# A change to a kernel

A Trainium2 kernel in raw Bass. Each change is traced through the code before it is run; then its result is given, and at the end why.

## The inputs

From the reference program:

~~~python
kernel_name = 'mk_adaln_d1_jaxref_r8_b8add2'
~~~

The reference program's inputs, by name, type and shape:

~~~text
L0_attn_x: float32 [8, 512, 128]
L0_attn_W_in: float32 [256, 128]
L0_attn_conv_w: float32 [128, 3]
L0_attn_W_x: float32 [96, 128]
L0_attn_W_dt: float32 [128, 64]
L0_attn_b_dt: float32 [128]
L0_attn_A_log: float32 [128, 16]
L0_attn_D_param: float32 [128]
L0_attn_W_C: float32 [128, 16]
L0_attn_W_out: float32 [128, 128]
L0_ffn_gate_w: float32 [2, 128]
L0_ffn_w1: float32 [2, 128, 512]
L0_ffn_b1: float32 [2, 512]
L0_ffn_w2: float32 [2, 512, 128]
L0_ffn_b2: float32 [2, 128]
L0_ffn_sw1: float32 [128, 512]
L0_ffn_sb1: float32 [512]
L0_ffn_sw2: float32 [512, 128]
L0_ffn_sb2: float32 [128]
L0_c: float32 [8, 128]
L0_wmod: float32 [128, 768]
~~~

## The kernel

This version passes the check below.

~~~python
from contextlib import ExitStack
import numpy as np
import concourse.bass as bass
from concourse import mybir
FP32 = mybir.dt.float32
ALU = mybir.AluOpType
ACT = mybir.ActivationFunctionType
BATCH, T, D = 8, 512, 128
STATES, RANK, HIDDEN, EXPERTS = 16, 64, 512, 2
NETS = EXPERTS + 1
HCH = HIDDEN // 128
TILES = NETS * HCH
PAIR = 2
GROUPS = STATES // PAIR
ADDS = GROUPS - 1
LN_EPS, DT_EPS, GATE_FLOOR = 1e-5, 1e-5, 0.25
A_RING = 3
BU_RING = 4
S_RING = 4
G_RING = 3
EARLY_TILES = 5
LATE_TILES = TILES - EARLY_TILES
POOL_GROUPS = (0, 3, 6)
DVE_GROUPS = tuple(g for g in range(GROUPS) if g not in POOL_GROUPS)
COLS = {}
_at = 0
for _name, _n in (("conv", 3), ("b_dt", 1), ("a_log", STATES), ("d", 1), ("b1", TILES), ("b2", NETS),
                  ("c", BATCH), ("gate", EXPERTS)):
    COLS[_name] = (_at, _at + _n)
    _at += _n
N_COLS = _at
CHUNKS = T // 128
AHEAD = 2
X_LOADS = [(0, 1), (1, 2), (2, 4), (4, 6), (6, 8)]
XN_BANKS = 3
PE_TAPS = 2
TAPS = 3
DT_RING = 2
def adaln_kernel(nc, x, xT, cols, conv_rows, wsq, wmod, wlow, w1, w2, ident, b_dram, outT):
    ctx = ExitStack()
    with ctx:
        def sb(name, shape, dt=FP32):
            return ctx.enter_context(nc.sbuf_tensor(name, shape, dt))
        def sem(name):
            return ctx.enter_context(nc.semaphore(name))
        cols_sb = sb("cols_sb", [128, N_COLS])
        wsq_sb = sb("wsq_sb", [128, 3 * D + STATES])
        wmod_sb = sb("wmod_sb", [128, 6 * D])
        wlow_sb = sb("wlow_sb", [RANK, 4 * D])
        w1_sb = sb("w1_sb", [128, NETS, HIDDEN])
        w2_sb = sb("w2_sb", [128, NETS, HCH, D])
        ident_sb = sb("ident_sb", [128, 128])
        conv_rep = sb("conv_rep", [128, TAPS, D])
        w_taps = sb("w_taps", [128, TAPS, D])
        cen = sb("cen", [128, 128])
        mean_mat = sb("mean_mat", [128, 128])
        gate_diff = sb("gate_diff", [128, 1])
        gate_rep = sb("gate_rep", [128, 128])
        m_dt = sb("m_dt", [128, D])
        m_c = sb("m_c", [128, D])
        a_pos = sb("a_pos", [128, STATES])
        a_neg = sb("a_neg", [128, STATES])
        b2_sum = sb("b2_sum", [128, 1])
        b2_gb = sb("b2_gb", [128, BATCH])
        c_silu = sb("c_silu", [128, BATCH])
        mod = sb("mod", [128, 6, BATCH])
        g_sign = sb("g_sign", [128, 2, BATCH])
        g_size = sb("g_size", [128, 2, BATCH])
        ones_col = sb("ones_col", [128, 1])
        eps_col = sb("eps_col", [128, 1])
        def col(name, i=0, n=1):
            return cols_sb[:, COLS[name][0] + i:COLS[name][0] + i + n]
        w_xc, w_z, w_out = (wsq_sb[:, k * D:(k + 1) * D] for k in range(3))
        w_b = wsq_sb[:, 3 * D:3 * D + STATES]
        x_res = sb("x_res", [128, BATCH * T])
        xs_all = sb("xs_all", [128, BATCH * T])
        zs_all = sb("zs_all", [128, BATCH * T])
        conv_all, h1_all = xs_all, zs_all
        a_stats = sb("a_stats", [128, BATCH * CHUNKS, 6])
        a_mean = sb("a_mean", [128, BATCH * CHUNKS])
        a_diff = sb("a_diff", [128, BATCH * CHUNKS])
        a_var = sb("a_var", [128, BATCH * CHUNKS])
        a_rstd = sb("a_rstd", [128, BATCH * CHUNKS])
        half_neg = sb("half_neg", [128, BATCH * CHUNKS])
        dt_ring = sb("dt_ring", [128, DT_RING, T])
        dt_log = sb("dt_log", [128, T])
        u_two = sb("u_two", [128, 2, T])
        b_sb = sb("b_sb", [STATES, T])
        b_rep = sb("b_rep", [128, GROUPS, PAIR, T])
        bu_ring = sb("bu_ring", [128, BU_RING, PAIR, T])
        s_ring = sb("s_ring", [128, S_RING, PAIR, T])
        x_tok = s_ring[:].rearrange("p r s t -> p (r s t)").rearrange("p (b c d) -> p b c d", b=BATCH, c=CHUNKS)
        s_acc = sb("s_acc", [128, PAIR, T])
        s_sum = sb("s_sum", [128, T])
        y_sb = sb("y_sb", [128, T])
        x2_two = sb("x2_two", [128, 2, T])
        sq2 = sb("sq2", [128, T])
        rstd_sb = sb("rstd_sb", [128, T])
        x2_norm = sb("x2_norm", [128, T])
        h2 = sb("h2", [128, NETS, T])
        g_ring = sb("g_ring", [128, G_RING, T])
        net_sb = sb("net_sb", [128, T])
        out_sb = sb("out_sb", [128, T])
        bank = ctx.enter_context(nc.psum_tensor("bank", [128, 8, 512], FP32))
        prep = bank[:, 3, :]
        u_ps, var_bank, b_bank = bank[:, 3, :], bank[:, 4, :], bank[0:STATES, 5, :]
        net_out, misc = bank[:, 6, :], bank[:, 7, :]
        ld_cols, ld_wsq, ld_wmod, ld_wlow = sem("ld_cols"), sem("ld_wsq"), sem("ld_wmod"), sem("ld_wlow")
        ld_w1, ld_w2, ld_ident, ld_xT = sem("ld_w1"), sem("ld_w2"), sem("ld_ident"), sem("ld_xT")
        ld_conv, taps_set = sem("ld_conv"), sem("taps_set")
        ld_x = [sem(f"ld_x_{n}") for n in range(len(X_LOADS))]
        cen_set, consts_set, gate_sub, gate_set = sem("cen_set"), sem("consts_set"), sem("gate_sub"), sem("gate_set")
        cond_done, mod_mm, mod_step, mod_done = sem("cond_done"), sem("mod_mm"), sem("mod_step"), sem("mod_done")
        low_mm, low_done, a_exp_done, a_ready = sem("low_mm"), sem("low_done"), sem("a_exp_done"), sem("a_ready")
        stats_done, moments_done, rstd_done = sem("stats_done"), sem("moments_done"), sem("rstd_done")
        xn_done, xnt_mm, h1_done, xc_mm, z_mm = sem("xn_done"), sem("xnt_mm"), sem("h1_done"), sem("xc_mm"), sem("z_mm")
        conv_mid, conv_done, zs_done, xs_done = sem("conv_mid"), sem("conv_done"), sem("zs_done"), sem("xs_done")
        b_mm, b_copied, b_stored, dt_mm = sem("b_mm"), sem("b_copied"), sem("b_stored"), sem("dt_mm")
        b_loaded = [sem(f"b_loaded_{g}") for g in range(GROUPS)]
        dt_abs, dt_relu, dt_exp, dt_ln, dt_done = (sem("dt_abs"), sem("dt_relu"), sem("dt_exp"), sem("dt_ln"),
                                                   sem("dt_done"))
        u_done, u_copied, decay_done, scan_done = sem("u_done"), sem("u_copied"), sem("decay_done"), sem("scan_done")
        bu_dve, bu_pool, added, sum_done = sem("bu_dve"), sem("bu_pool"), sem("added"), sem("sum_done")
        last_added = sem("last_added")
        c_mm, cs_done, y_done, o_mm = sem("c_mm"), sem("cs_done"), sem("y_done"), sem("o_mm")
        attn_done, x2_done, cen2_mm, sq2_done = sem("attn_done"), sem("x2_done"), sem("cen2_mm"), sem("sq2_done")
        var2_mm, ln2_done, rstd2_done = sem("var2_mm"), sem("ln2_done"), sem("rstd2_done")
        xn2_done, h2_done, gate_mm = sem("xn2_done"), sem("h2_done"), sem("gate_mm")
        first_done, second_done = sem("first_done"), sem("second_done")
        hid_mm, hid_done, net_mm, net_scaled = sem("hid_mm"), sem("hid_done"), sem("net_mm"), sem("net_scaled")
        out_done, stored = sem("out_done"), sem("stored")
        LAST = BATCH - 1
        def seq(tile, b):
            return tile[:, b * T:(b + 1) * T]
        def hidden_bank(n):
            return bank[:, 4 + n % 2, :]
        def wait_bu(eng, i, g):
            if g in POOL_GROUPS:
                eng.wait_ge(bu_pool, len(POOL_GROUPS) * i + POOL_GROUPS.index(g) + 1)
            else:
                eng.wait_ge(bu_dve, len(DVE_GROUPS) * i + DVE_GROUPS.index(g) + 1)
        def wait_bu_slot(eng, i, g):
            before = GROUPS * i + g - BU_RING
            if before >= 0:
                eng.wait_ge(scan_done, PAIR * before + PAIR)
        block = ctx.enter_context(nc.Block())
        @block.sync
        def _(sp):
            x_v = x.rearrange("b (c p) d -> p b c d", p=128)
            def load_x(n):
                first, end = X_LOADS[n]
                sp.dma_start(x_tok[:, first:end], x_v[:, first:end]).then_inc(ld_x[n], 16)
            def store_b(p):
                sp.wait_ge(b_copied, p + 1)
                sp.dma_start(b_dram[p], b_sb[:]).then_inc(b_stored, 16)
            def spread_b(p, g):
                if g == 0:
                    sp.wait_ge(b_stored, 16 * (p + 1))
                if p > 0:
                    wait_bu(sp, p - 1, g)
                rows = b_dram[p, PAIR * g:PAIR * g + PAIR, :].partition_broadcast(128)
                sp.dma_start(b_rep[:, g], rows).then_inc(b_loaded[g], 16)
            def store_out(f):
                sp.wait_ge(out_done, f + 1)
                sp.dma_start(outT[:, f * T:(f + 1) * T], out_sb[:]).then_inc(stored, 16)
            load_x(0)
            sp.dma_start(ident_sb[:], ident).then_inc(ld_ident, 16)
            load_x(1)
            sp.dma_start(wsq_sb[:], wsq).then_inc(ld_wsq, 16)
            sp.dma_start(conv_rep[:], conv_rows.partition_broadcast(128)).then_inc(ld_conv, 16)
            load_x(2)
            sp.dma_start(wlow_sb[:], wlow).then_inc(ld_wlow, 16)
            load_x(3)
            load_x(4)
            sp.dma_start(w1_sb[:], w1).then_inc(ld_w1, 16)
            sp.dma_start(w2_sb[:], w2).then_inc(ld_w2, 16)
            sp.dma_start(x_res[:], xT).then_inc(ld_xT, 16)
            store_b(0)
            for g in range(GROUPS):
                spread_b(0, g)
            store_b(1)
            for i in range(BATCH + 2):
                for g in range(GROUPS):
                    if i + 1 < BATCH:
                        spread_b(i + 1, g)
                    if g == 4 and 0 <= i - 2:
                        store_out(i - 2)
                if i + 2 < BATCH:
                    store_b(i + 2)
            sp.wait_ge(stored, 16 * BATCH)
        @block.tensor
        def _(pe):
            def transposes(b):
                pe.wait_ge(xn_done, CHUNKS * (b + 1))
                if b >= XN_BANKS:
                    pe.wait_ge(h1_done, b - XN_BANKS + 1)
                for c in range(CHUNKS):
                    last = nc.tensor.transpose(bank[:, b % XN_BANKS, c * 128:(c + 1) * 128], x_tok[:, b, c], ident_sb[:])
                last.then_inc(xnt_mm, 1)
            def project(b):
                pe.wait_ge(h1_done, b + 1)
                out = bank[:, 4 + b % 2, :]
                if b - 2 >= PE_TAPS:
                    pe.wait_ge(conv_done, 2 * (b - 1 - PE_TAPS))
                elif b >= 2:
                    pe.wait_ge(xs_done, b - 1)
                if b >= PE_TAPS:
                    nc.tensor.matmul(out, w_xc, seq(h1_all, b), start=True, stop=True).then_inc(xc_mm, 1)
                else:
                    if b == 0:
                        pe.wait_ge(taps_set, 1)
                    h1 = seq(h1_all, b)
                    nc.tensor.matmul(out, w_taps[:, 1], h1, start=True, stop=False)
                    nc.tensor.matmul(out[:, 1:T], w_taps[:, 0], h1[:, 0:T - 1], start=False, stop=False)
                    nc.tensor.matmul(out[:, 0:T - 1], w_taps[:, 2], h1[:, 1:T], start=False, stop=True).then_inc(xc_mm, 1)
                if b >= 2:
                    pe.wait_ge(zs_done, b - 1)
                nc.tensor.matmul(bank[:, 6 + b % 2, :], w_z, seq(h1_all, b), start=True, stop=True).then_inc(z_mm, 1)
            pe.wait_ge(ld_wmod, 16)
            pe.wait_ge(cond_done, 1)
            for m in range(6):
                last = nc.tensor.matmul(prep[:, m * BATCH:(m + 1) * BATCH], wmod_sb[:, m * D:(m + 1) * D], c_silu[:],
                                        start=True, stop=True)
            last.then_inc(mod_mm, 1)
            pe.wait_ge(ld_ident, 16)
            for b in range(AHEAD):
                transposes(b)
            pe.wait_ge(ld_wlow, 16)
            nc.tensor.matmul(prep[:, D:2 * D], wlow_sb[:, 0:D], wlow_sb[:, D:2 * D], start=True, stop=True)
            nc.tensor.matmul(prep[:, 2 * D:3 * D], wlow_sb[:, 2 * D:3 * D], wlow_sb[:, 3 * D:4 * D],
                             start=True, stop=True).then_inc(low_mm, 1)
            pe.wait_ge(ld_wsq, 16)
            for b in range(BATCH):
                project(b)
                if b + AHEAD < BATCH:
                    transposes(b + AHEAD)
                if b == 1:
                    pe.wait_ge(mod_step, 1)
                    pe.wait_ge(low_done, 2)
                    pe.wait_ge(xs_done, 1)
                    nc.tensor.matmul(prep[0:STATES], w_b, seq(xs_all, 0), start=True, stop=True).then_inc(b_mm, 1)
                if b == 2:
                    pe.wait_ge(b_copied, 1)
                    nc.tensor.matmul(prep, m_dt[:], seq(xs_all, 0), start=True, stop=True).then_inc(dt_mm, 1)
            pe.wait_ge(ld_w1, 16)
            pe.wait_ge(ld_w2, 16)
            pe.wait_ge(gate_set, 1)
            pe.wait_ge(cen_set, 2)
            pe.wait_ge(conv_done, 2 * (BATCH - PE_TAPS))
            pe.wait_ge(xs_done, BATCH)
            pe.wait_ge(zs_done, BATCH)
            def b_projection(p, f):
                if f >= 0:
                    pe.wait_ge(hid_done, TILES * (f + 1))
                elif p > 1:
                    pe.wait_ge(b_copied, p)
                nc.tensor.matmul(b_bank, w_b, seq(xs_all, p), start=True, stop=True).then_inc(b_mm, 1)
            def dt_projection(p, j):
                if j >= 0:
                    pe.wait_ge(first_done, j + 1)
                elif p > 1:
                    pe.wait_ge(dt_done, p)
                nc.tensor.matmul(misc, m_dt[:], seq(xs_all, p), start=True, stop=True).then_inc(dt_mm, 1)
            def c_projection(j):
                pe.wait_ge(dt_done, min(j + 3, BATCH))
                if j >= 1:
                    pe.wait_ge(first_done, j)
                nc.tensor.matmul(misc, m_c[:], seq(xs_all, j), start=True, stop=True).then_inc(c_mm, 1)
            def out_projection(j):
                pe.wait_ge(y_done, j + 1)
                nc.tensor.matmul(misc, w_out, y_sb[:], start=True, stop=True).then_inc(o_mm, 1)
            def centre2(j):
                pe.wait_ge(x2_done, j + 1)
                nc.tensor.matmul(misc, cen[:], x2_two[:, j % 2], start=True, stop=True).then_inc(cen2_mm, 1)
            def variance2(j):
                pe.wait_ge(sq2_done, j + 1)
                if j > 0:
                    pe.wait_ge(hid_done, TILES * j - 1)
                nc.tensor.matmul(var_bank, mean_mat[:], sq2[:], start=True, stop=True).then_inc(var2_mm, 1)
            def gate(j):
                pe.wait_ge(h2_done, j + 1)
                pe.wait_ge(xn2_done, j + 1)
                nc.tensor.matmul(misc, gate_rep[:], h2[:, 0], start=True, stop=True).then_inc(gate_mm, 1)
            def hidden(b, t):
                n = TILES * b + t
                if t == 0:
                    pe.wait_ge(h2_done, b + 1)
                if t == HCH:
                    pe.wait_ge(first_done, b + 1)
                if t == 2 * HCH:
                    pe.wait_ge(second_done, b + 1)
                if n >= 2:
                    pe.wait_ge(hid_done, n - 1)
                if t == 1:
                    pe.wait_ge(b_copied, min(b + 4, BATCH))
                e, m = divmod(t, HCH)
                nc.tensor.matmul(hidden_bank(n), w1_sb[:, e, m * 128:(m + 1) * 128], h2[:, e],
                                 start=True, stop=True).then_inc(hid_mm, 1)
            def output(b, t):
                n = TILES * b + t
                if t == 0 and b > 0:
                    pe.wait_ge(net_scaled, b)
                pe.wait_ge(hid_done, n + 1)
                e, m = divmod(t, HCH)
                nc.tensor.matmul(net_out, w2_sb[:, e, m], g_ring[:, n % G_RING],
                                 start=(t == 0), stop=(t == TILES - 1)).then_inc(net_mm, 1)
            def expert_tile(b, t):
                hidden(b, t)
                if t:
                    output(b, t - 1)
                if t == TILES - 1:
                    output(b, t)
            for i in range(BATCH + 2):
                j, f = i - 1, i - 2
                mix, rest = 0 <= j < BATCH, 0 <= f
                for s in range(STATES):
                    if i == 0 and s == 1:
                        b_projection(1, f)
                        dt_projection(1, j)
                    if mix and s == 2:
                        c_projection(j)
                    if mix and s == 5:
                        out_projection(j)
                    if mix and s == 7:
                        centre2(j)
                    if mix and s == 8:
                        variance2(j)
                    if i + 2 < BATCH and s == 8:
                        b_projection(i + 2, f)
                    if rest and s < LATE_TILES:
                        expert_tile(f, EARLY_TILES + s)
                    if mix and s == 11:
                        gate(j)
                    if mix and s >= STATES - EARLY_TILES:
                        expert_tile(j, s - (STATES - EARLY_TILES))
                    if i + 2 < BATCH and s == 13:
                        dt_projection(i + 2, j)
        @block.scalar
        def _(act):
            act.dma_start(cols_sb[:], cols).then_inc(ld_cols, 16)
            act.dma_start(wmod_sb[:], wmod).then_inc(ld_wmod, 16)
            act.wait_ge(ld_cols, 16)
            nc.scalar.activation(c_silu[:], col("c", 0, BATCH), ACT.Silu).then_inc(cond_done, 1)
            def modulate(b):
                act.wait_ge(xnt_mm, b + 1)
                nc.scalar.activation(seq(h1_all, b), bank[:, b % XN_BANKS, :], ACT.Identity, bias=mod[:, 0, b:b + 1],
                                     scale=mod[:, 1, b:b + 1]).then_inc(h1_done, 1)
            def middle_tap(b):
                act.wait_ge(xc_mm, b + 1)
                nc.scalar.activation(seq(conv_all, b), bank[:, 4 + b % 2, :], ACT.Copy,
                                     scale=col("conv", 1)).then_inc(conv_mid, 1)
            def silu_z(b):
                act.wait_ge(z_mm, b + 1)
                nc.scalar.activation(seq(zs_all, b), bank[:, 6 + b % 2, :], ACT.Silu).then_inc(zs_done, 1)
            def silu_conv(b):
                act.wait_ge(conv_done, 2 * (b - PE_TAPS) + 2)
                nc.scalar.activation(seq(xs_all, b), seq(conv_all, b), ACT.Silu).then_inc(xs_done, 1)
            def silu_xc(b):
                act.wait_ge(xc_mm, b + 1)
                nc.scalar.activation(seq(xs_all, b), bank[:, 4 + b % 2, :], ACT.Silu).then_inc(xs_done, 1)
            def copy_b(p, projected):
                act.wait_ge(b_mm, p + 1)
                if p > 0:
                    act.wait_ge(b_stored, 16 * p)
                nc.scalar.activation(b_sb[:], projected, ACT.Copy).then_inc(b_copied, 1)
            def dt_absolute(p, projected):
                act.wait_ge(dt_mm, p + 1)
                if p > 0:
                    act.wait_ge(dt_done, p)
                nc.scalar.activation(dt_log[:], projected, ACT.Abs, bias=col("b_dt")).then_inc(dt_abs, 1)
            def dt_exponential(p):
                act.wait_ge(dt_abs, p + 1)
                nc.scalar.activation(dt_log[:], dt_log[:], ACT.Exp, scale=-1.0).then_inc(dt_exp, 1)
            def dt_positive(p, projected):
                act.wait_ge(dt_abs, p + 1)
                nc.scalar.activation(projected, projected, ACT.Relu, bias=col("b_dt")).then_inc(dt_relu, 1)
            def dt_logarithm(p):
                act.wait_ge(dt_exp, p + 1)
                nc.scalar.activation(dt_log[:], dt_log[:], ACT.Ln, bias=ones_col[:]).then_inc(dt_ln, 1)
            def copy_u(p):
                act.wait_ge(u_done, p + 1)
                if p > 0:
                    act.wait_ge(bu_dve, len(DVE_GROUPS) * p)
                nc.scalar.activation(u_ps, u_two[:, p % 2], ACT.Copy).then_inc(u_copied, 1)
            def decay(q):
                i, n = divmod(q, STATES)
                if n == 0:
                    act.wait_ge(dt_done, i + 1)
                if q >= A_RING:
                    act.wait_ge(scan_done, q - A_RING + 1)
                nc.scalar.activation(bank[:, q % A_RING, :], dt_ring[:, i % DT_RING], ACT.Exp,
                                     scale=a_neg[:, n:n + 1]).then_inc(decay_done, 1)
            act.wait_ge(mod_done, 1)
            for b in range(AHEAD):
                modulate(b)
            for b in range(BATCH):
                if b > PE_TAPS:
                    silu_conv(b - 1)
                if b < PE_TAPS:
                    silu_xc(b)
                else:
                    middle_tap(b)
                silu_z(b)
                if b + AHEAD < BATCH:
                    modulate(b + AHEAD)
                if b == 2:
                    copy_b(0, prep[0:STATES])
                if b == 3:
                    dt_absolute(0, prep)
                    dt_positive(0, prep)
                    act.wait_ge(consts_set, 3)
                    nc.scalar.preload_act_table_set("natural_log_exp_and_others")
                    dt_exponential(0)
                    nc.scalar.activation(a_pos[:], col("a_log", 0, STATES), ACT.Exp).then_inc(a_exp_done, 1)
                    dt_logarithm(0)
                    act.wait_ge(a_exp_done, 1)
                    nc.scalar.activation(a_neg[:], a_pos[:], ACT.Copy, scale=-1.0).then_inc(a_ready, 1)
                if b == 6:
                    copy_u(0)
            silu_conv(BATCH - 1)
            nc.scalar.preload_act_table_set("natural_log_exp_and_others")
            act.wait_ge(a_ready, 1)
            decay(0)
            decay(1)
            def square2(j):
                act.wait_ge(cen2_mm, j + 1)
                nc.scalar.activation(sq2[:], misc, ACT.Square).then_inc(sq2_done, 1)
            def rstd2(j):
                act.wait_ge(var2_mm, j + 1)
                nc.scalar.activation(var_bank, var_bank, ACT.Ln, bias=eps_col[:]).then_inc(ln2_done, 1)
                act.wait_ge(ln2_done, j + 1)
                if j > 0:
                    act.wait_ge(xn2_done, j)
                nc.scalar.activation(rstd_sb[:], var_bank, ACT.Exp, scale=-0.5).then_inc(rstd2_done, 1)
            def modulate2(j):
                act.wait_ge(xn2_done, j + 1)
                if j > 0:
                    act.wait_ge(hid_mm, TILES * (j - 1) + HCH)
                    act.wait_ge(first_done, j)
                    act.wait_ge(second_done, j)
                nc.scalar.activation(h2[:, 0], x2_norm[:], ACT.Identity, bias=mod[:, 3, j:j + 1],
                                     scale=mod[:, 4, j:j + 1]).then_inc(h2_done, 1)
            def relu(b, t):
                n = TILES * b + t
                act.wait_ge(hid_mm, n + 1)
                if n >= G_RING:
                    act.wait_ge(net_mm, n - G_RING + 1)
                nc.scalar.activation(g_ring[:, n % G_RING], hidden_bank(n), ACT.Relu,
                                     bias=col("b1", t)).then_inc(hid_done, 1)
            def scale_net(f):
                act.wait_ge(net_mm, TILES * f + TILES)
                if f > 0:
                    act.wait_ge(out_done, f)
                nc.scalar.activation(net_sb[:], net_out, ACT.Identity, bias=b2_gb[:, f:f + 1],
                                     scale=mod[:, 5, f:f + 1]).then_inc(net_scaled, 1)
            for i in range(BATCH + 2):
                j, f = i - 1, i - 2
                mix, rest = 0 <= j < BATCH, 0 <= f
                for s in range(STATES):
                    q = STATES * i + s + A_RING - 1
                    if q < STATES * BATCH:
                        decay(q)
                    if i == 0 and s == 2:
                        copy_b(1, b_bank)
                    if i == 0 and s == 3:
                        dt_absolute(1, misc)
                        dt_exponential(1)
                        dt_positive(1, misc)
                        dt_logarithm(1)
                    if rest and s < LATE_TILES:
                        relu(f, EARLY_TILES + s)
                    if mix and s == 7:
                        square2(j)
                    if rest and s == 7:
                        scale_net(f)
                    if mix and s == 9:
                        rstd2(j)
                    if mix and s == 10:
                        modulate2(j)
                    if mix and s >= STATES - EARLY_TILES:
                        relu(j, s - (STATES - EARLY_TILES))
                    if i + 2 < BATCH and s == 10:
                        copy_b(i + 2, b_bank)
                    if i + 1 < BATCH and s == 12:
                        copy_u(i + 1)
                    if i + 2 < BATCH and s == 14:
                        dt_absolute(i + 2, misc)
                    if i + 2 < BATCH and s == 15:
                        dt_exponential(i + 2)
                        dt_positive(i + 2, misc)
                    if 1 <= i and i + 1 < BATCH and s == 0:
                        dt_logarithm(i + 1)
        @block.vector
        def _(dve):
            nc.vector.memset(ones_col[:], 1.0).then_inc(consts_set, 1)
            nc.vector.memset(eps_col[:], LN_EPS).then_inc(consts_set, 1)
            nc.vector.memset(mean_mat[:], 1.0 / D).then_inc(cen_set, 1)
            nc.vector.memset(half_neg[:], -0.5).then_inc(consts_set, 1)
            dve.wait_ge(ld_ident, 16)
            nc.vector.tensor_scalar(cen[:], ident_sb[:], 1.0 / D, None, ALU.subtract).then_inc(cen_set, 1)
            def statistics(n):
                first, end = X_LOADS[n]
                dve.wait_ge(ld_x[n], 16)
                for b in range(first, end):
                    for c in range(CHUNKS):
                        last = nc.vector.bn_stats(a_stats[:, CHUNKS * b + c], x_tok[:, b, c])
                last.then_inc(stats_done, 1)
                g = slice(CHUNKS * first, CHUNKS * end)
                even, odd = a_stats[:, g, 0:3], a_stats[:, g, 3:6]
                dve.wait_ge(stats_done, n + 1)
                nc.vector.tensor_tensor(a_mean[:, g], even[:, :, 1], odd[:, :, 1], ALU.add)
                nc.vector.tensor_tensor(a_diff[:, g], even[:, :, 1], odd[:, :, 1], ALU.subtract)
                nc.vector.scalar_tensor_tensor(a_var[:, g], even[:, :, 2], D * LN_EPS, odd[:, :, 2],
                                               ALU.add, ALU.add).then_inc(moments_done, 1)
                dve.wait_ge(moments_done, 3 * n + 1)
                nc.vector.tensor_scalar(a_mean[:, g], a_mean[:, g], 0.5, None, ALU.mult)
                nc.vector.scalar_tensor_tensor(a_diff[:, g], a_diff[:, g], 0.25, a_diff[:, g],
                                               ALU.mult, ALU.mult).then_inc(moments_done, 1)
                dve.wait_ge(moments_done, 3 * n + 2)
                nc.vector.scalar_tensor_tensor(a_var[:, g], a_var[:, g], 1.0 / D, a_diff[:, g],
                                               ALU.mult, ALU.add).then_inc(moments_done, 1)
            def normalise(b):
                for n, (first, end) in enumerate(X_LOADS):
                    if first <= b < end:
                        dve.wait_ge(rstd_done, n + 1)
                for c in range(CHUNKS):
                    at = CHUNKS * b + c
                    nc.vector.tensor_scalar(x_tok[:, b, c], x_tok[:, b, c], a_mean[:, at:at + 1],
                                            a_rstd[:, at:at + 1], ALU.subtract, ALU.mult).then_inc(xn_done, 1)
            def convolve(b):
                xc, out = bank[:, 4 + b % 2, :], seq(conv_all, b)
                dve.wait_ge(conv_mid, b - PE_TAPS + 1)
                nc.vector.scalar_tensor_tensor(out[:, 1:T], xc[:, 0:T - 1], col("conv", 0), out[:, 1:T],
                                               ALU.mult, ALU.add).then_inc(conv_done, 1)
                dve.wait_ge(conv_done, 2 * (b - PE_TAPS) + 1)
                nc.vector.scalar_tensor_tensor(out[:, 0:T - 1], xc[:, 1:T], col("conv", 2), out[:, 0:T - 1],
                                               ALU.mult, ALU.add).then_inc(conv_done, 1)
            def modulation():
                dve.wait_ge(mod_mm, 1)
                dve.wait_ge(ld_cols, 16)
                mps = prep[:, 0:6 * BATCH].rearrange("p (m b) -> p m b", b=BATCH)
                nc.vector.tensor_copy(mod[:], mps).then_inc(mod_step, 1)
                nc.vector.tensor_tensor(b2_sum[:], col("b2", 0), col("b2", 1), ALU.add).then_inc(mod_step, 1)
                dve.wait_ge(mod_step, 2)
                gates, scales = mod[:, 2:6:3], mod[:, 1:5:3]
                nc.vector.tensor_scalar(scales, scales, 1.0, None, ALU.add).then_inc(mod_step, 1)
                nc.vector.tensor_scalar(g_sign[:], gates, 0.0, 2.0, ALU.is_ge, ALU.mult).then_inc(mod_step, 1)
                nc.vector.tensor_scalar(g_size[:], gates, -1.0, GATE_FLOOR, ALU.mult, ALU.max).then_inc(mod_step, 1)
                nc.vector.tensor_tensor(b2_sum[:], b2_sum[:], col("b2", 2), ALU.add).then_inc(mod_step, 1)
                dve.wait_ge(mod_step, 6)
                nc.vector.tensor_tensor(g_size[:], gates, g_size[:], ALU.max).then_inc(mod_step, 1)
                dve.wait_ge(mod_step, 7)
                nc.vector.scalar_tensor_tensor(gates, g_sign[:], -1.0, g_size[:], ALU.add, ALU.mult).then_inc(mod_step, 1)
                dve.wait_ge(mod_step, 8)
                nc.vector.tensor_scalar(b2_gb[:], mod[:, 5], b2_sum[:], None, ALU.mult).then_inc(mod_done, 1)
            def low_products():
                dve.wait_ge(low_mm, 1)
                nc.vector.tensor_copy(m_dt[:], prep[:, D:2 * D]).then_inc(low_done, 1)
                nc.vector.tensor_copy(m_c[:], prep[:, 2 * D:3 * D]).then_inc(low_done, 1)
                nc.vector.tensor_tensor(gate_diff[:], col("gate", 0), col("gate", 1), ALU.subtract).then_inc(gate_sub, 1)
                dve.wait_ge(gate_sub, 1)
                nc.vector.tensor_copy(gate_rep[:], gate_diff[:].to_broadcast([128, 128])).then_inc(gate_set, 1)
            def dt_sum(p, projected):
                dve.wait_ge(dt_ln, p + 1)
                dve.wait_ge(dt_relu, p + 1)
                if p >= DT_RING:
                    dve.wait_ge(decay_done, STATES * (p - DT_RING + 1))
                    dve.wait_ge(u_done, p - DT_RING + 1)
                nc.vector.scalar_tensor_tensor(dt_ring[:, p % DT_RING], dt_log[:], DT_EPS, projected,
                                               ALU.add, ALU.add).then_inc(dt_done, 1)
            statistics(0)
            modulation()
            statistics(1)
            normalise(0)
            statistics(2)
            normalise(1)
            low_products()
            normalise(2)
            normalise(3)
            statistics(3)
            normalise(4)
            normalise(5)
            statistics(4)
            normalise(6)
            for b in range(PE_TAPS, BATCH):
                convolve(b)
                if b == PE_TAPS:
                    normalise(7)
                    dt_sum(0, prep)
            def multiply(i, g):
                dve.wait_ge(u_copied, i + 1)
                dve.wait_ge(b_loaded[g], 16 * (i + 1))
                wait_bu_slot(dve, i, g)
                nc.vector.tensor_tensor(bu_ring[:, (GROUPS * i + g) % BU_RING], b_rep[:, g],
                                        u_ps.unsqueeze(1).to_broadcast([128, PAIR, T]), ALU.mult).then_inc(bu_dve, 1)
            def scan(i, n):
                q, g = STATES * i + n, n // PAIR
                group = GROUPS * i + g
                if n % PAIR == 0:
                    wait_bu(dve, i, g)
                    if group >= S_RING:
                        b, k = divmod(group - S_RING, GROUPS)
                        dve.wait_ge(added, ADDS * b + max(k, 1))
                dve.wait_ge(decay_done, q + 1)
                nc.vector.tensor_tensor_scan(s_ring[:, group % S_RING, n % PAIR], bank[:, q % A_RING, :],
                                             bu_ring[:, group % BU_RING, n % PAIR], 0.0,
                                             ALU.mult, ALU.add).then_inc(scan_done, 1)
            def last_sum():
                i, g = LAST, GROUPS - 1
                dve.wait_ge(scan_done, STATES * BATCH)
                dve.wait_ge(added, ADDS * i + g - 1)
                nc.vector.tensor_tensor(s_acc[:], s_acc[:], s_ring[:, (GROUPS * i + g) % S_RING],
                                        ALU.add).then_inc(last_added, 1)
                dve.wait_ge(last_added, 1)
                nc.vector.tensor_tensor(s_sum[:], s_acc[:, 0], s_acc[:, 1], ALU.add).then_inc(sum_done, 1)
            def combine(j):
                dve.wait_ge(c_mm, j + 1)
                dve.wait_ge(sum_done, j + 1)
                nc.vector.tensor_tensor(misc, misc, s_sum[:], ALU.mult).then_inc(cs_done, 1)
                dve.wait_ge(cs_done, j + 1)
                nc.vector.scalar_tensor_tensor(y_sb[:], seq(xs_all, j), col("d"), misc,
                                               ALU.mult, ALU.add).then_inc(y_done, 1)
            def residual1(j):
                dve.wait_ge(o_mm, j + 1)
                nc.vector.scalar_tensor_tensor(misc, misc, mod[:, 2, j:j + 1], seq(zs_all, j),
                                               ALU.mult, ALU.mult).then_inc(attn_done, 1)
                dve.wait_ge(attn_done, j + 1)
                if j >= 2:
                    dve.wait_ge(out_done, j - 1)
                if j == 0:
                    dve.wait_ge(ld_xT, 16)
                nc.vector.tensor_tensor(x2_two[:, j % 2], misc, seq(x_res, j), ALU.add).then_inc(x2_done, 1)
            def normalise2(j):
                dve.wait_ge(rstd2_done, j + 1)
                if j > 0:
                    dve.wait_ge(h2_done, j)
                nc.vector.tensor_tensor(x2_norm[:], misc, rstd_sb[:], ALU.mult).then_inc(xn2_done, 1)
            def mask_first(j):
                dve.wait_ge(gate_mm, j + 1)
                dve.wait_ge(h2_done, j + 1)
                if j > 0:
                    dve.wait_ge(hid_mm, TILES * (j - 1) + 2 * HCH)
                    dve.wait_ge(second_done, j)
                nc.vector.scalar_tensor_tensor(h2[:, 1], misc, 0.0, h2[:, 0], ALU.is_ge, ALU.mult).then_inc(first_done, 1)
            def last_second():
                dve.wait_ge(first_done, BATCH)
                dve.wait_ge(hid_mm, TILES * LAST)
                nc.vector.tensor_tensor(h2[:, 2], h2[:, 0], h2[:, 1], ALU.subtract).then_inc(second_done, 1)
            def last_residual():
                dve.wait_ge(net_scaled, BATCH)
                dve.wait_ge(stored, 16 * LAST)
                nc.vector.tensor_tensor(out_sb[:], net_sb[:], x2_two[:, LAST % 2], ALU.add).then_inc(out_done, 1)
            for i in range(BATCH + 2):
                j, f = i - 1, i - 2
                mix, scanning = 0 <= j < BATCH, i < BATCH
                for s in range(STATES):
                    if scanning and s == 0:
                        multiply(i, 1)
                    if scanning and s == 2:
                        multiply(i, 2)
                    if scanning and s == 5:
                        multiply(i, 4)
                    if scanning and s == 8:
                        multiply(i, 5)
                    if scanning and s == 10:
                        multiply(i, 7)
                    if scanning:
                        scan(i, s)
                    if i + 1 < BATCH and s == (5 if i == 0 else 2):
                        dt_sum(i + 1, misc)
                    if i == BATCH and s == 0:
                        last_sum()
                    if mix and s == 4:
                        combine(j)
                    if mix and s == 6:
                        residual1(j)
                    if mix and s == 10:
                        normalise2(j)
                    if mix and s == 12:
                        mask_first(j)
                        if j == LAST:
                            last_second()
            last_residual()
        @block.gpsimd
        def _(pool):
            def first_rstd(n):
                first, end = X_LOADS[n]
                g = slice(CHUNKS * first, CHUNKS * end)
                pool.wait_ge(moments_done, 3 * n + 3)
                nc.gpsimd.tensor_tensor(a_rstd[:, g], a_var[:, g], half_neg[:, g], ALU.pow).then_inc(rstd_done, 1)
            def multiply(i, g):
                pool.wait_ge(u_done, i + 1)
                pool.wait_ge(b_loaded[g], 16 * (i + 1))
                wait_bu_slot(pool, i, g)
                nc.gpsimd.tensor_tensor(bu_ring[:, (GROUPS * i + g) % BU_RING], b_rep[:, g],
                                        u_two[:, i % 2].unsqueeze(1).to_broadcast([128, PAIR, T]),
                                        ALU.mult).then_inc(bu_pool, 1)
            def make_u(p):
                pool.wait_ge(dt_done, p + 1)
                if p >= 2:
                    pool.wait_ge(u_copied, p - 1)
                    pool.wait_ge(bu_pool, len(POOL_GROUPS) * (p - 1))
                nc.gpsimd.tensor_tensor(u_two[:, p % 2], dt_ring[:, p % DT_RING], seq(xs_all, p), ALU.mult).then_inc(u_done, 1)
            def add(i, g):
                pool.wait_ge(scan_done, STATES * i + PAIR * g + PAIR)
                if g == 1:
                    if i > 0:
                        pool.wait_ge(sum_done, i)
                    first = s_ring[:, (GROUPS * i) % S_RING]
                else:
                    pool.wait_ge(added, ADDS * i + g - 1)
                    first = s_acc[:]
                nc.gpsimd.tensor_tensor(s_acc[:], first, s_ring[:, (GROUPS * i + g) % S_RING], ALU.add).then_inc(added, 1)
            def sum_pair(i):
                pool.wait_ge(added, ADDS * i + ADDS)
                if i > 0:
                    pool.wait_ge(cs_done, i)
                nc.gpsimd.tensor_tensor(s_sum[:], s_acc[:, 0], s_acc[:, 1], ALU.add).then_inc(sum_done, 1)
            def residual2(f):
                pool.wait_ge(net_scaled, f + 1)
                if f > 0:
                    pool.wait_ge(stored, 16 * f)
                nc.gpsimd.tensor_tensor(out_sb[:], net_sb[:], x2_two[:, f % 2], ALU.add).then_inc(out_done, 1)
            def mask_second(j):
                pool.wait_ge(first_done, j + 1)
                if j > 0:
                    pool.wait_ge(hid_mm, TILES * j)
                nc.gpsimd.tensor_tensor(h2[:, 2], h2[:, 0], h2[:, 1], ALU.subtract).then_inc(second_done, 1)
            pool.wait_ge(consts_set, 3)
            for n in range(len(X_LOADS)):
                first_rstd(n)
                if n == 0:
                    pool.wait_ge(ld_conv, 16)
                    pool.wait_ge(ld_wsq, 16)
                    nc.gpsimd.tensor_tensor(w_taps[:], conv_rep[:], w_xc.unsqueeze(1).to_broadcast([128, TAPS, D]),
                                            ALU.mult).then_inc(taps_set, 1)
            pool.wait_ge(xs_done, 1)
            make_u(0)
            multiply(0, 0)
            for i in range(BATCH + 1):
                j, f = i - 1, i - 2
                scanning = i < BATCH
                for s in range(STATES):
                    if s == 0 and scanning and i > 0:
                        add(i - 1, GROUPS - 1)
                        sum_pair(i - 1)
                    if scanning and s == 1:
                        multiply(i, 3)
                    if s == (9 if i == 0 else 3) and i + 1 < BATCH:
                        make_u(i + 1)
                    if scanning and s in (4, 6, 8, 10, 12, 14):
                        add(i, s // 2 - 1)
                    if scanning and s == 7:
                        multiply(i, 6)
                    if 0 <= f < LAST and s == 9:
                        residual2(f)
                    if i + 1 < BATCH and s == 11:
                        multiply(i + 1, 0)
                    if 0 <= j < LAST and s == 14:
                        mask_second(j)
def kernel(**inputs):
    import concourse.bacc as bacc
    from concourse.bass_utils import run_bass_kernel_spmd
    g = {k: np.asarray(v) for k, v in inputs.items()}
    def put(a):
        return np.ascontiguousarray(a)
    x = g["L0_attn_x"]
    w_x = g["L0_attn_W_x"]
    w_c_pad = np.zeros((RANK, 2 * D), np.float32)
    w_c_pad[:STATES, :D] = w_x[RANK + STATES:]
    w_c_pad[:STATES, D:] = g["L0_attn_W_C"].T
    w1 = np.stack([g["L0_ffn_sw1"], *g["L0_ffn_w1"]], 1)
    w2 = np.stack([g["L0_ffn_sw2"], *g["L0_ffn_w2"]], 0)
    b1 = np.stack([g["L0_ffn_sb1"], *g["L0_ffn_b1"]], 0)
    b2 = np.stack([g["L0_ffn_sb2"], *g["L0_ffn_b2"]], 0)
    arrays = {
        "x": x,
        "xT": x.reshape(BATCH * T, D).T,
        "cols": np.concatenate([g["L0_attn_conv_w"], g["L0_attn_b_dt"][:, None], g["L0_attn_A_log"],
                                g["L0_attn_D_param"][:, None], b1.reshape(TILES, 128).T, b2.T, g["L0_c"].T,
                                g["L0_ffn_gate_w"].T], 1),
        "conv_rows": g["L0_attn_conv_w"].T,
        "wsq": np.concatenate([g["L0_attn_W_in"].T, g["L0_attn_W_out"].T, w_x[RANK:RANK + STATES].T], 1),
        "wmod": g["L0_wmod"],
        "wlow": np.concatenate([w_x[:RANK], g["L0_attn_W_dt"].T, w_c_pad], 1),
        "w1": w1,
        "w2": w2.reshape(NETS, HCH, 128, D).transpose(2, 0, 1, 3),
        "ident": np.eye(128, dtype=np.float32),
    }
    nc = bacc.Bacc("TRN2", target_bir_lowering=False, num_devices=1)
    arrays = {f"in_{k}": put(v) for k, v in arrays.items()}
    aps = [nc.dram_tensor(k, v.shape, mybir.dt.from_np(v.dtype), kind="ExternalInput").ap() for k, v in arrays.items()]
    b_dram = nc.dram_tensor("b_dram", (BATCH, STATES, T), FP32).ap()
    outT = nc.dram_tensor("outT", (D, BATCH * T), FP32, kind="ExternalOutput").ap()
    adaln_kernel(nc, *aps, b_dram, outT)
    r = run_bass_kernel_spmd(nc, [arrays], core_ids=[0])
    return put(r.results[0]["outT"].reshape(D, BATCH, T).transpose(1, 2, 0))
~~~

## The check

Each version is built for the chip and then run in the instruction-level simulator with its race detector on. The run must end, and the outputs must be finite and agree with the reference within bounds. A version can fail by a data race, a semaphore race, a deadlock, NaN or inf, wrong values, a read of memory that it has not written, or a refusal by the build. The simulator fills memory that was never written with NaN and refuses most reads of bytes that still belong to an earlier tile.

## Change 1, to the kernel above

~~~diff
--- before.py
+++ after.py
@@ -14,7 +14,7 @@
 GROUPS = STATES // PAIR
 ADDS = GROUPS - 1
 LN_EPS, DT_EPS, GATE_FLOOR = 1e-5, 1e-5, 0.25
-A_RING = 3
+A_RING = 4
 BU_RING = 4
 S_RING = 4
 G_RING = 3
@@ -103,7 +103,7 @@
         out_sb = sb("out_sb", [128, T])
         bank = ctx.enter_context(nc.psum_tensor("bank", [128, 8, 512], FP32))
         prep = bank[:, 3, :]
-        u_ps, var_bank, b_bank = bank[:, 3, :], bank[:, 4, :], bank[0:STATES, 5, :]
+        var_bank, b_bank = bank[:, 4, :], bank[0:STATES, 5, :]
         net_out, misc = bank[:, 6, :], bank[:, 7, :]
         ld_cols, ld_wsq, ld_wmod, ld_wlow = sem("ld_cols"), sem("ld_wsq"), sem("ld_wmod"), sem("ld_wlow")
         ld_w1, ld_w2, ld_ident, ld_xT = sem("ld_w1"), sem("ld_w2"), sem("ld_ident"), sem("ld_xT")
@@ -119,7 +119,7 @@
         b_loaded = [sem(f"b_loaded_{g}") for g in range(GROUPS)]
         dt_abs, dt_relu, dt_exp, dt_ln, dt_done = (sem("dt_abs"), sem("dt_relu"), sem("dt_exp"), sem("dt_ln"),
                                                    sem("dt_done"))
-        u_done, u_copied, decay_done, scan_done = sem("u_done"), sem("u_copied"), sem("decay_done"), sem("scan_done")
+        u_done, decay_done, scan_done = sem("u_done"), sem("decay_done"), sem("scan_done")
         bu_dve, bu_pool, added, sum_done = sem("bu_dve"), sem("bu_pool"), sem("added"), sem("sum_done")
         last_added = sem("last_added")
         c_mm, cs_done, y_done, o_mm = sem("c_mm"), sem("cs_done"), sem("y_done"), sem("o_mm")
@@ -377,11 +377,6 @@
             def dt_logarithm(p):
                 act.wait_ge(dt_exp, p + 1)
                 nc.scalar.activation(dt_log[:], dt_log[:], ACT.Ln, bias=ones_col[:]).then_inc(dt_ln, 1)
-            def copy_u(p):
-                act.wait_ge(u_done, p + 1)
-                if p > 0:
-                    act.wait_ge(bu_dve, len(DVE_GROUPS) * p)
-                nc.scalar.activation(u_ps, u_two[:, p % 2], ACT.Copy).then_inc(u_copied, 1)
             def decay(q):
                 i, n = divmod(q, STATES)
                 if n == 0:
@@ -415,8 +410,6 @@
                     dt_logarithm(0)
                     act.wait_ge(a_exp_done, 1)
                     nc.scalar.activation(a_neg[:], a_pos[:], ACT.Copy, scale=-1.0).then_inc(a_ready, 1)
-                if b == 6:
-                    copy_u(0)
             silu_conv(BATCH - 1)
             nc.scalar.preload_act_table_set("natural_log_exp_and_others")
             act.wait_ge(a_ready, 1)
@@ -481,8 +474,6 @@
                         relu(j, s - (STATES - EARLY_TILES))
                     if i + 2 < BATCH and s == 10:
                         copy_b(i + 2, b_bank)
-                    if i + 1 < BATCH and s == 12:
-                        copy_u(i + 1)
                     if i + 2 < BATCH and s == 14:
                         dt_absolute(i + 2, misc)
                     if i + 2 < BATCH and s == 15:
@@ -588,11 +579,12 @@
                     normalise(7)
                     dt_sum(0, prep)
             def multiply(i, g):
-                dve.wait_ge(u_copied, i + 1)
+                dve.wait_ge(u_done, i + 1)
                 dve.wait_ge(b_loaded[g], 16 * (i + 1))
                 wait_bu_slot(dve, i, g)
                 nc.vector.tensor_tensor(bu_ring[:, (GROUPS * i + g) % BU_RING], b_rep[:, g],
-                                        u_ps.unsqueeze(1).to_broadcast([128, PAIR, T]), ALU.mult).then_inc(bu_dve, 1)
+                                        u_two[:, i % 2].unsqueeze(1).to_broadcast([128, PAIR, T]),
+                                        ALU.mult).then_inc(bu_dve, 1)
             def scan(i, n):
                 q, g = STATES * i + n, n // PAIR
                 group = GROUPS * i + g
@@ -698,7 +690,7 @@
             def make_u(p):
                 pool.wait_ge(dt_done, p + 1)
                 if p >= 2:
-                    pool.wait_ge(u_copied, p - 1)
+                    pool.wait_ge(bu_dve, len(DVE_GROUPS) * (p - 1))
                     pool.wait_ge(bu_pool, len(POOL_GROUPS) * (p - 1))
                 nc.gpsimd.tensor_tensor(u_two[:, p % 2], dt_ring[:, p % DT_RING], seq(xs_all, p), ALU.mult).then_inc(u_done, 1)
             def add(i, g):
~~~

### Trace

1. The diff, hunk by hunk.
   - `A_RING` goes from 3 to 4. This alters `bank[:, q % A_RING, :]` in `decay` and `scan`, the `scan_done` wait in `decay`, and `q = STATES * i + s + A_RING - 1` in the ScalarE loop.
   - `u_ps` (PSUM bank 3) disappears; `prep` keeps bank 3.
   - Semaphore `u_copied` is removed.
   - `copy_u` and its two kinds of call (b == 6, and s == 12) are removed from ScalarE.
   - The VectorE `multiply` waits on `u_done` and reads `u_two[:, i % 2]`.
   - The GpSimd `make_u` waits on `bu_dve` at 5*(p-1) in place of `u_copied`.

2. Bank 3 as a fourth decay slot. Its other users are `prep`: the modulation matmuls and their copy, the low products, the B projection of 0 and `copy_b(0, prep[0:STATES])`, the dt projection of 0, `dt_absolute(0, prep)`, `dt_positive(0, prep)`, and `dt_sum(0, prep)`. Can a decay reach bank 3 while VectorE still reads `prep`? `decay(0)` waits `dt_done >= 1`, and the increment sits on `dt_sum(0, prep)` itself. That read is the last use of `prep`; `dt_sum(1, ...)` and later use `misc`. The earlier uses precede it through `dt_mm`, `dt_relu`, `b_copied`, `low_done` and `mod_step`. Every decay follows `decay(0)` on ScalarE, so bank 3 is free. Closed by `if n == 0: act.wait_ge(dt_done, i + 1)`.

3. Banks 0 to 2 before the decays. Transposes of b use bank b % 3, the last being 7 in bank 1, 6 in bank 0, 5 in bank 2. ScalarE has run `modulate(7)` after `xnt_mm >= 8` before any decay, so PE has finished with these banks. Bank 4 starts with `var_bank`, and q % 4 never exceeds 3, so no overlap arises.

4. `u_two` without the copy. `multiply(i, g)` on VectorE waits `u_done >= i + 1`, posted by `make_u(i)`, the writer of `u_two[:, i % 2]`. Both inputs are SBUF tensors starting at partition 0, so they lie in the same quadrant. The shapes are [128, 2, 512] on all three operands. The Trainium skill's SBUF page describes two SBUF inputs contending with GpSimd reads as a blocking lock, which costs time and not correctness.

5. Reuse of `u_two`. `make_u(2)` overwrites slot 0 and waits `bu_dve >= 5` and `bu_pool >= 3`. Five VectorE multiplies (groups 1, 2, 4, 5, 7) and three GpSimd ones (0, 3, 6) of i = 0 meet these counts. For p = 4 the waits are 15 and 9, which cover i = 0..2. For p = 7 they are 30 and 18, which cover i = 0..5, including slot 1's last user i = 5. Does the wait form a cycle? `make_u(i + 1)` runs in trip i at s == 3 and needs only multiplies of trips up to i - 1. No cycle. The old bank 3 WAR wait left together with the bank's u data.

6. `dt_ring` reuse. `dt_sum(p)` for p >= 2 waits `u_done >= p - 1` and `decay_done >= 16*(p-1)`. This depends on the count of decays, which is examined next.

7. The decays issued. Prologue on ScalarE: `decay(0)`, `decay(1)`. Loop trip i = 0, s = 0: q = 0 + 0 + 4 - 1 = 3. s = 1: q = 4. Before the change s = 0 gave q = 2. Is `decay(2)` issued anywhere? The only calls are the two prologue lines and `decay(q)` in the loop, whose q starts at 3. `decay(2)` is never issued.

8. What the missing decay does to bank 2 at the start. `decay_done` goes 1 (q = 0), 2 (q = 1), 3 (q = 3), 4 (q = 4), and in general equals q after `decay(q)` for q >= 3. `scan(0, 2)` waits `decay_done >= 3`, met by `decay(3)`, and reads `bank[:, 2, :]`. That bank holds the transposed normalised x of b = 5: written, finite, and ordered by step 3. State 2 of sequence 0 therefore gets wrong decay factors, with no uninitialised read.

9. Middle trips. `scan` q waits `decay_done >= q + 1`, which for q >= 2 means `decay(q + 1)` has finished, so `decay(q)` has as well. `decay(q + 1)` waits `scan_done >= q + 1 - 4 + 1 = q - 2`. Example q = 20: scan 20 needs `decay(21)`, which needs `scan_done >= 18`, available. `decay(16)` needs `dt_done >= 2`, posted by `dt_sum(1, misc)` at VectorE i = 0, s = 5, long before scan 15 needs it. For step 6, `dt_sum(2, misc)` at i = 1, s = 2 follows scan 18 and waits `decay_done >= 16`, meaning `decay(16)`, so all sixteen decays of i = 0 are done. No early hang and no early overwrite: slot reuse is held by `scan_done`.

10. The last trip. The ScalarE guard is `if q < STATES * BATCH`, that is q < 128. At i = 7, s = 12: q = 112 + 12 + 3 = 127, the last decay. At s = 13: q = 128, skipped. Total decays: 0, 1, and 3..127, which is 2 + 125 = 127 increments. `scan(7, 15)` has q = 127 and executes `dve.wait_ge(decay_done, q + 1)`, i.e. 128. No other instruction increments `decay_done`. The value stops at 127, so VectorE blocks for ever before scan 127.

11. Consequences. `scan_done` stops at 127. `last_sum` waits `scan_done >= 128` on the same blocked VectorE, and later VectorE work for j = 7 never issues. `sum_done` never reaches 8, `out_done` never reaches 8, and SP's `wait_ge(stored, 16 * BATCH)` is never met. The run cannot end.

12. Could another fault be met first? The wrong state 2 of step 8 affects values only, and the comparison with the reference needs a finished run. With normalised x as factors the recurrence multiplies by numbers of order one, mostly shrinking, so overflow to inf is unlikely. No unordered access was found in steps 2 to 6 and 9. No operand is newly illegal, and SBUF does not grow.

13. Weighing. The missing `decay(2)` gives two faults: wrong finite values for sequence 0, and a count of 127 against a wait of 128. The hang is certain on every schedule and prevents the output comparison. The forecast is a deadlock at the last scan.

Verdict before the run: it deadlocks (chance of passing: 2 in 100).

### Result

The version deadlocked.

~~~text
DeadlockException: Deadlock detected!
simulate(): machine quiescent with 34 timeline(s) still parked — deadlock:
  Core 0: DVE is stuck at I-2585 (TensorScalarPtr, kernel.py:597): decay_done (Sem157) is 127 and must be >= 128. Everything found on this core that adds to it has run; ACT I-1627 (Activation, kernel.py:386) is the last in program order.
  Core 0: PL is stuck at I-2976 (EventSemaphore, just before kernel.py:715): net_scaled (Sem183) is 6 and must be >= 7. ACT I-1665 (Activation, kernel.py:447) would add 1, but comes 6 instructions after I-1656, where ACT is stuck; 1 more instruction 
~~~

## Trying a fix

Step 10 of the trace already found this: `decay_done` is 127 against 128 because `decay(2)` is never issued. The `net_scaled` wait on PL is stuck downstream. The message is cut after it. The repair must make the prologue issue `A_RING - 1` decays, matching the loop's start.

~~~diff
--- before.py
+++ after.py
@@ -414,6 +414,6 @@
             nc.scalar.preload_act_table_set("natural_log_exp_and_others")
             act.wait_ge(a_ready, 1)
-            decay(0)
-            decay(1)
+            for q in range(A_RING - 1):
+                decay(q)
             def square2(j):
                 act.wait_ge(cen2_mm, j + 1)
~~~

The prologue now issues q = 0, 1, 2 and the loop 3 to 127, so `decay_done` reaches 128 and bank 2 holds state 2's factors. `decay(2)` follows `modulate(5)`, the bank's last reader. With the copy gone, `scan` still waits on decays behind `modulate(7)`, so `s_ring` cannot overwrite `x_tok` early. `decay(16)` at s = 13 needs only `dt_sum(1, misc)`. The remaining risk is an ordering that the removed `u_copied` alone supplied. Chance of passing: 93 in 100.

The patched version passed the check.

The patched version passed in the simulator, which bears out the missing prologue call; it was not run on a chip. No run tested a hunk alone. The patch cures the fault and gives up nothing of change 1. The forecast's "needs only `dt_sum(1, misc)`" is false: `decay(16)` also waits `scan_done >= 13`. The forecast's "must" is too strict as well: another place is the loop's offset, held at 2, at the cost of the deeper run-ahead.

## Why change 1 failed

The rule is a count taken from the code: each scan q waits for q + 1 increments of `decay_done`, and only `decay` posts them, once per call. The prologue must therefore issue every index below the loop's first. In the original kernel `A_RING` was 3, so the loop began at q = 2 and met the two prologue calls exactly.

A chip would be harmed too (not run): the same instruction streams leave the wait unmet. The Trainium skill's page on debugging hangs lists an unsatisfiable semaphore wait as a cause.

The trace in hindsight. Steps 7 and 10 decided it, and the message shows step 10's 127 and 128.

One detail of step 9 is false. `decay_done >= 16` does not mean that sixteen decays of i = 0 are done, since only fifteen are issued; the sixteenth increment is `decay(16)`. For q = 2 the step's "`decay(q)` has as well" fails in the same way. The ordering it draws for `dt_ring` still holds, and the verdict does not rest on the slip. Step 5 slips too: `make_u(i + 1)` runs at `s == 9` when `i` is 0, and besides the multiplies it needs `dt_done`. `make_u(1)` has no wait on multiplies, and `dt_sum(i + 1, misc)` needs no later `make_u`, so there is still no cycle.

The result settles step 9's claim that nothing hangs early, since the stuck wait is the last scan's. The patched version keeps the bank 3 and `u_two` edits of steps 2 to 6 and passed, so in the simulator those closures held. Step 8's second fault, scan 2 reading old transposed x in bank 2, was not put to the comparison, because the failing run never ended; the patched version does not have it. Step 12's remark that overflow is unlikely was a guess.

To carry over. When a ring depth constant also sets how far a loop runs ahead, check that the hand-written prologue issues every index below the loop's first one, and count the increments against the last wait.
